# Reworked tail of the pipelined conditional-residual kernel: clamping, residual adds and hand-offs for the last tiles spread over ScalarE, VectorE and GpSimd

A Trainium2 kernel in raw Bass, reviewed for correctness before it was run.

## The reference

~~~python
import numpy as np
import jax
import jax.numpy as jnp
def _softmax(x, axis=-1):
    return jax.nn.softmax(x, axis=axis)
def _gelu(x):
    return jax.nn.gelu(x, approximate=True)
def _silu(x):
    return jax.nn.silu(x)
def _sigmoid(x):
    return jax.nn.sigmoid(x)
def _layernorm(x, axis=-1, eps=1e-05):
    m = jnp.mean(x, axis=axis, keepdims=True)
    v = jnp.var(x, axis=axis, keepdims=True)
    return (x - m) / jnp.sqrt(v + eps)
def _scatter_add(tgt, idx, src, axis=0):
    return tgt.at[idx].add(src)
def _segment_sum(src, seg, n):
    return jax.ops.segment_sum(src, seg, n)
kernel_name = 'mk_cond_resid_d2_seqx_r4_539967'
def setup_inputs(seed: int=0):
    np.random.seed(seed)
    _w = jnp.asarray
    def _rec_inputs():
        import jax
        import jax.numpy as jnp
        _rk = jax.random.key(seed)
        x = -0.000125 + 0.9999 * jax.random.normal(jax.random.fold_in(_rk, 1), (64, 64, 256), jnp.float32)
        _lenS = 64 - jax.random.randint(jax.random.fold_in(_rk, 7), (64,), 0, max(1, 64 // 4) + 1, jnp.int32)
        _lenS2 = 64 - jax.random.randint(jax.random.fold_in(_rk, 8), (64,), 0, max(1, 64 // 4) + 1, jnp.int32)
        cond_512 = 0.0061147 + 1.02565 * jax.random.normal(jax.random.fold_in(_rk, 11), (64, 128), jnp.float32)
        return (x, cond_512)
    x, cond_512 = _rec_inputs()
    def _L0_cond_setup():
        import jax, jax.numpy as jnp
        import numpy as np
        B, S, D, H, C = (8, 1024, 256, 64, 128)
        INIT_RANGE = 0.01
        key = jax.random.key(seed)
        ks = jax.random.split(key, 6)
        return {'hidden_states': jax.random.normal(ks[0], (B, S, D), dtype=jnp.float32), 'conditions': jax.random.normal(ks[1], (B, C), dtype=jnp.float32), 'down_project': jax.random.normal(ks[2], (D, H), dtype=jnp.float32) * INIT_RANGE, 'down_gamma': jax.random.normal(ks[3], (C, H), dtype=jnp.float32), 'down_beta': jnp.zeros((C, H), dtype=jnp.float32), 'up_project': jax.random.normal(ks[4], (H, D), dtype=jnp.float32) * INIT_RANGE, 'up_gamma': jax.random.normal(ks[5], (C, D), dtype=jnp.float32), 'up_beta': jnp.zeros((C, D), dtype=jnp.float32)}
    _L0_cond_all = _L0_cond_setup()
    _L0_cond_in = {k: v for k, v in _L0_cond_all.items() if k in ('down_project', 'down_gamma', 'down_beta', 'up_project', 'up_gamma', 'up_beta')}
    del _L0_cond_all
    def _L1_cond_setup():
        import jax, jax.numpy as jnp
        import numpy as np
        W_DIM = 128
        CLAMP = 256.0
        key = jax.random.key(seed)
        ks = jax.random.split(key, 6)
        B, L, C = (8, 2048, 256)
        return {'x': jax.random.normal(ks[0], (B, L, C), dtype=jnp.float32), 'w': jax.random.normal(ks[1], (B, W_DIM), dtype=jnp.float32), 'weight': jax.random.normal(ks[2], (C, C), dtype=jnp.float32), 'bias': jax.random.normal(ks[3], (C,), dtype=jnp.float32), 'affine_w': jax.random.normal(ks[4], (C, W_DIM), dtype=jnp.float32), 'affine_b': jnp.ones((C,), dtype=jnp.float32)}
    _L1_cond_all = _L1_cond_setup()
    _L1_cond_in = {k: v for k, v in _L1_cond_all.items() if k in ('weight', 'bias', 'affine_w', 'affine_b')}
    del _L1_cond_all
    return {'x': x, 'cond_512': cond_512, 'L0_cond_down_project': _L0_cond_in['down_project'], 'L0_cond_down_gamma': _L0_cond_in['down_gamma'], 'L0_cond_down_beta': _L0_cond_in['down_beta'], 'L0_cond_up_project': _L0_cond_in['up_project'], 'L0_cond_up_gamma': _L0_cond_in['up_gamma'], 'L0_cond_up_beta': _L0_cond_in['up_beta'], 'L1_cond_weight': _L1_cond_in['weight'], 'L1_cond_bias': _L1_cond_in['bias'], 'L1_cond_affine_w': _L1_cond_in['affine_w'], 'L1_cond_affine_b': _L1_cond_in['affine_b']}
def reference(x, cond_512, L0_cond_down_project, L0_cond_down_gamma, L0_cond_down_beta, L0_cond_up_project, L0_cond_up_gamma, L0_cond_up_beta, L1_cond_weight, L1_cond_bias, L1_cond_affine_w, L1_cond_affine_b):
    import jax
    import jax.numpy as jnp
    def _L0_cond_ref(hidden_states, conditions, down_project, down_gamma, down_beta, up_project, up_gamma, up_beta):
        import jax, jax.numpy as jnp
        import numpy as np
        B, S, D, H, C = (8, 1024, 256, 64, 128)
        INIT_RANGE = 0.01
        dg = conditions @ down_gamma
        db = conditions @ down_beta
        ug = conditions @ up_gamma
        ub = conditions @ up_beta
        w_down = down_project[None, :, :] * dg[:, None, :] + db[:, None, :]
        down = jnp.einsum('bsd,bdh->bsh', hidden_states, w_down)
        act = jax.nn.relu(down)
        w_up = up_project[None, :, :] * ug[:, None, :] + ub[:, None, :]
        up = jnp.einsum('bsh,bhd->bsd', act, w_up)
        return up + hidden_states
    def _L1_cond_ref(x, w, weight, bias, affine_w, affine_b):
        import jax, jax.numpy as jnp
        import numpy as np
        W_DIM = 128
        CLAMP = 256.0
        B, L, C = x.shape
        gain = 1.0 / np.sqrt(W_DIM).astype(np.float32)
        styles = w @ (affine_w * gain).T + affine_b
        ws = weight[None, :, :] * styles[:, None, :]
        dcoefs = jax.lax.rsqrt(jnp.sum(ws * ws, axis=2) + 1e-08)
        xm = x * styles[:, None, :]
        y = jnp.einsum('blc,oc->blo', xm, weight)
        y = y * dcoefs[:, None, :]
        y = jnp.clip(y + bias, -CLAMP, CLAMP)
        return y
    x = x + _L0_cond_ref(x, cond_512, L0_cond_down_project, L0_cond_down_gamma, L0_cond_down_beta, L0_cond_up_project, L0_cond_up_gamma, L0_cond_up_beta)
    x = x + _L1_cond_ref(x, cond_512, L1_cond_weight, L1_cond_bias, L1_cond_affine_w, L1_cond_affine_b)
    return x
_drawn_inputs = setup_inputs
def setup_inputs(seed=0):
    import zlib
    import numpy as np
    out = dict(_drawn_inputs(seed))
    spreads = {'L0_cond_down_beta': (0.0, 0.1),
     'L0_cond_up_beta': (0.0, 0.1),
     'L1_cond_affine_b': (1.0, 0.2)}
    factors = {'L1_cond_bias': 49.459}
    for name, (base, spread) in spreads.items():
        noise = np.random.default_rng([zlib.crc32(name.encode()), seed]).standard_normal(out[name].shape)
        drawn = base * np.exp(spread * noise) if base else spread * noise
        out[name] = jnp.asarray(drawn.astype(out[name].dtype))
    for name, factor in factors.items():
        out[name] = (out[name] * factor).astype(out[name].dtype)
    return out
~~~

## The kernel before

This version passed the check below.

~~~python
from collections import namedtuple
from contextlib import ExitStack
import concourse.bass as bass
from concourse import mybir
ALU = mybir.AluOpType
ACT = mybir.ActivationFunctionType
F32 = mybir.dt.float32
F32R = mybir.dt.float32r
P = 128
Tile = namedtuple("Tile", "n parity half")
CLAMP = 256.0
EPS = 1e-8
def bass_cond_resid(nc, x, cond, down_project, down_gamma, down_beta, up_project, up_gamma, up_beta,
                    weight, bias, affine_w, affine_b, out):
    B, S, D = x.shape
    H = down_project.shape[1]
    C = cond.shape[1]
    DC = D // P
    T = 512
    TB = T // S
    TILES = B * S // T
    TJ = T // P
    HT = T // 2
    HB = TB // 2
    GAIN = float(C) ** -0.5
    WARM = 8
    assert H == P // 2 and C == P and DC == 2 and TILES >= 8 and TILES % 2 == 0
    x_tiles = x.rearrange("b s d -> (b s) d").rearrange("(t j p) d -> t p j d", p=P, j=TJ)
    out_tiles = out.rearrange("b s d -> (b s) d").rearrange("(t j p) d -> t p j d", p=P, j=TJ)
    with ExitStack() as ctx:
        def sb(name, shape, dt=F32):
            return ctx.enter_context(nc.sbuf_tensor(name, shape, dt))
        def psum(name, shape):
            return ctx.enter_context(nc.psum_tensor(name, shape, F32))
        def sem(name):
            return ctx.enter_context(nc.semaphore(name))
        ident = sb("ident", [P, P])
        ones = sb("ones", [P, H])
        ones_r = sb("ones_r", [P, P], F32R)
        cond_sb = sb("cond_sb", [B, C])
        condT = sb("condT", [C, B])
        dp_sb = sb("dp_sb", [P, DC, H])
        dgb_sb = sb("dgb_sb", [C, 2, H])
        up_sb = sb("up_sb", [P, D])
        up_hi = sb("up_hi", [P, D], F32R)
        up_lo = sb("up_lo", [P, D], F32R)
        ugb_sb = sb("ugb_sb", [C, 2, D])
        w_sb = sb("w_sb", [P, DC, D])
        wT = sb("wT", [P, DC, D])
        wT_sq = sb("wT_sq", [P, DC, D])
        aff_sb = sb("aff_sb", [P, DC, C])
        affT = sb("affT", [C, D])
        vec_rows = sb("vec_rows", [2 * DC, P])
        vec_cols = sb("vec_cols", [P, 2 * DC])
        down_tab = sb("down_tab", [P, 2, TILES, HB])
        up_tab = sb("up_tab", [P, 2, DC, B])
        style = sb("style", [P, DC, B])
        style_sq = sb("style_sq", [P, DC, B])
        demod = sb("demod", [P, DC, B])
        dm_q = sb("dm_q", [P, DC, B])
        dm_r = sb("dm_r", [P, DC, B])
        dm_t = sb("dm_t", [P, DC, B])
        x_nat = sb("x_nat", [P, 2, TJ, D])
        xT = sb("xT", [P, 2, DC, T])
        sum_sc = sb("sum_sc", [P, HT])
        act_hl = sb("act_hl", [P, 2, T], F32R)
        act_sum = sb("act_sum", [P, T])
        off_sc = sb("off_sc", [P, DC, T])
        x2 = sb("x2", [P, TILES, DC, T])
        xm = sb("xm", [P, 2, DC, T])
        z = sb("z", [P, 2, DC, T])
        out_nat = sb("out_nat", [P, TILES, TJ, D])
        ps_io = psum("ps_io", [P, 2 * T])
        ps_down = psum("ps_down", [P, 2, HT])
        pre = ps_down[:, 0]
        ps_sum = psum("ps_sum", [P, T])
        ps_up = psum("ps_up", [P, DC, T])
        ps_y = psum("ps_y", [P, DC, T])
        x_loaded = [sem(f"x_loaded{i}") for i in range(2)]
        out_stored = sem("out_stored")
        cond_in, dp_in, dgb_in, up_in = sem("cond_in"), sem("dp_in"), sem("dgb_in"), sem("up_in")
        ugb_in, w_in, aff_in, vec_in = sem("ugb_in"), sem("w_in"), sem("aff_in"), sem("vec_in")
        zeroed, ident_ready, ones_ready = sem("zeroed"), sem("ident_ready"), sem("ones_ready")
        condT_ps, condT_sb = sem("condT_ps"), sem("condT_sb")
        dtab_ps, dtab_sb = sem("dtab_ps"), sem("dtab_sb")
        utab_ps, utab_sb = sem("utab_ps"), sem("utab_sb")
        affT_ps, affT_sb = sem("affT_ps"), sem("affT_sb")
        wT_ps, wT_sb, wsq_ready = sem("wT_ps"), sem("wT_sb"), sem("wsq_ready")
        style_ps, style_sb, ssq_ready = sem("style_ps"), sem("style_sb"), sem("ssq_ready")
        norm_ps, norm_ready, root_done, newton = sem("norm_ps"), sem("norm_ready"), sem("root_done"), sem("newton")
        up_hi_ready, up_lo_ready = sem("up_hi_ready"), sem("up_lo_ready")
        xT_ps, xT_sb, x_doubled = sem("xT_ps"), sem("xT_sb"), sem("x_doubled")
        down_ps, down_scaled, pre_ready = sem("down_ps"), sem("down_scaled"), sem("pre_ready")
        hi_ready, lo_ready = sem("hi_ready"), sem("lo_ready")
        up_ps, up_scaled, up_added, act_sum_ready = sem("up_ps"), sem("up_scaled"), sem("up_added"), sem("act_sum_ready")
        off_scaled, x2_ready, xm_ready = sem("off_scaled"), sem("x2_ready"), sem("xm_ready")
        end_off_scaled, end_x2_ready, end_xm_ready = sem("end_off_scaled"), sem("end_x2_ready"), sem("end_xm_ready")
        y_ps = [sem(f"y_ps{c}") for c in range(DC)]
        y_scaled = [sem(f"y_scaled{c}") for c in range(DC)]
        y_capped = [sem(f"y_capped{c}") for c in range(DC)]
        z_ready = [sem(f"z_ready{c}") for c in range(DC)]
        z_ps, out_ready = sem("z_ps"), sem("out_ready")
        FIRST = 3
        PAIRS = (TILES - 1 - FIRST) // 2
        LAST = TILES - 1
        assert FIRST + 2 * PAIRS == LAST
        def at(n):
            return Tile(n, n % 2, n // 2)
        def steady(eng, step):
            with eng.Fori(0, PAIRS) as pair:
                for u in range(2):
                    def tile(lag):
                        k = FIRST + u - lag
                        return Tile(2 * pair + k, k % 2, pair + k // 2)
                    step(tile)
        def wait(eng, s, count):
            if not isinstance(count, int) or count > 0:
                eng.wait_ge(s, count)
        def shared(t):
            return isinstance(t.n, int) and t.n >= TILES - 2
        def shares(t):
            return t.n - (TILES - 3)
        def per_batch(table):
            return table.unsqueeze(3).to_broadcast([P, table.shape[1], table.shape[2], S])
        def by_batch(tile):
            return tile.rearrange("p c (b s) -> p c b s", s=S)
        def chunk_by_batch(chunk):
            return chunk.rearrange("p (b s) -> p b s", s=S)
        def chunk_per_batch(table):
            return table.unsqueeze(2).to_broadcast([P, table.shape[1], S])
        def y_bank(t, c):
            if isinstance(t.n, int) and t.n == LAST:
                return ps_down[:].rearrange("p g t -> p (g t)") if c == 0 else ps_sum[:]
            return ps_y[:, c]
        block = ctx.enter_context(nc.Block())
        @block.sync
        def _(sp):
            def load(n, parity):
                wait(sp, xT_ps, n - 1)
                sp.dma_start(x_nat[:, parity], x_tiles[n]).then_inc(x_loaded[parity], 16)
            load(0, 0)
            sp.dma_start(cond_sb[:], cond).then_inc(cond_in, 16)
            sp.dma_start(dp_sb[:], down_project.rearrange("(c p) h -> p c h", p=P)).then_inc(dp_in, 16)
            sp.dma_start(dgb_sb[:, 0], down_gamma).then_inc(dgb_in, 16)
            sp.dma_start(dgb_sb[:, 1], down_beta).then_inc(dgb_in, 16)
            load(1, 1)
            with sp.Fori(1, TILES // 2) as pair:
                for parity in range(2):
                    load(2 * pair + parity, parity)
            with sp.Fori(0, LAST) as n:
                sp.wait_ge(out_ready, n + 2)
                sp.dma_start(out_tiles[n], out_nat[:, n]).then_inc(out_stored, 16)
            for part in range(2):
                sp.wait_ge(out_ready, TILES + 1 + part)
                blocks = slice(part * TJ // 2, (part + 1) * TJ // 2)
                sp.dma_start(out_tiles[LAST][:, blocks], out_nat[:, LAST, blocks]).then_inc(out_stored, 16)
            sp.wait_ge(out_stored, 16 * (TILES + 1))
        @block.scalar
        def _(act):
            act.wait_ge(condT_ps, 1)
            act.activation(condT[:], ps_sum[:, 0:B], ACT.Copy).then_inc(condT_sb, 1)
            act.sem_inc(out_ready, 1)
            def evacuate_xT(t):
                act.wait_ge(xT_ps, t.n + 1)
                wait(act, down_ps, t.n - 1)
                act.activation(xT[:, t.parity].rearrange("p c t -> p (c t)"), ps_io[:], ACT.Copy).then_inc(xT_sb, 1)
            def double(t):
                act.activation(x2[:, t.n].rearrange("p c t -> p (c t)"), ps_io[:], ACT.Copy,
                               scale=2.0).then_inc(x_doubled, 1)
            def relu_high(t):
                act.wait_ge(pre_ready, t.n + 1)
                wait(act, up_ps, t.n - 1)
                act.activation(act_hl[0:H, t.parity, 0:HT], pre[0:H], ACT.Relu)
                act.activation(act_hl[H:P, t.parity, HT:T], pre[H:P], ACT.Relu).then_inc(hi_ready, 1)
            def evacuate_sum(t):
                act.wait_ge(up_ps, t.n + 1)
                wait(act, off_scaled, t.n)
                act.activation(act_sum[:], ps_sum[:], ACT.Copy).then_inc(act_sum_ready, 1)
            def evacuate_out(t):
                act.wait_ge(z_ps, t.n + 1)
                act.activation(out_nat[:, t.n].rearrange("p j d -> p (j d)"), ps_io[:], ACT.Copy).then_inc(out_ready, 1)
            def evacuate_last(part):
                act.wait_ge(z_ps, TILES + part)
                act.activation(out_nat[:, LAST, part * TJ // 2:(part + 1) * TJ // 2].rearrange("p j d -> p (j d)"),
                               ps_io[:, part * T:(part + 1) * T], ACT.Copy).then_inc(out_ready, 1)
            def styles():
                act.wait_ge(affT_sb, 1)
                act.wait_ge(style_ps, 1)
                for c in range(DC):
                    last = act.activation(style[:, c], ps_sum[:, c * B:(c + 1) * B], ACT.Identity,
                                          bias=vec_cols[:, c:c + 1], scale=GAIN)
                last.then_inc(style_sb, 1)
            def evacuate_weight():
                act.wait_ge(wT_ps, 1)
                act.activation(wT[:].rearrange("p c o -> p (c o)"), ps_y[:, 0], ACT.Copy).then_inc(wT_sb, 1)
            def root():
                act.wait_ge(norm_ready, 1)
                act.activation(dm_t[:], dm_q[:], ACT.Sqrt).then_inc(root_done, 1)
            def demodulate(t, c):
                act.wait_ge(y_ps[c], t.n + 1)
                for b in range(TB):
                    tokens = ps_y[:, c, b * S:(b + 1) * S]
                    last = act.activation(tokens, tokens, ACT.Identity, bias=vec_cols[:, DC + c:DC + c + 1],
                                          scale=demod[:, c, bass.ds(t.n * TB + b, 1)])
                last.then_inc(y_scaled[c], 1)
            evacuate_xT(at(0))
            act.wait_ge(affT_ps, 1)
            act.activation(affT[:], ps_up[:, 1, 0:D], ACT.Copy)
            act.activation(vec_cols[:], ps_up[:, 1, D:D + 2 * DC], ACT.Copy).then_inc(affT_sb, 1)
            double(at(0))
            act.wait_ge(up_in, 32)
            act.activation(up_hi[:], up_sb[:], ACT.Copy).then_inc(up_hi_ready, 1)
            evacuate_xT(at(1))
            relu_high(at(0))
            styles()
            evacuate_weight()
            double(at(1))
            evacuate_sum(at(0))
            evacuate_xT(at(2))
            relu_high(at(1))
            root()
            double(at(2))
            evacuate_sum(at(1))
            evacuate_xT(at(3))
            relu_high(at(2))
            double(at(3))
            act.wait_ge(newton, 5)
            demodulate(at(0), 0)
            def step(tile):
                evacuate_xT(tile(-1))
                evacuate_sum(tile(1))
                relu_high(tile(0))
                double(tile(-1))
                demodulate(tile(2), 0)
                evacuate_out(tile(3))
            steady(act, step)
            evacuate_sum(at(LAST - 1))
            relu_high(at(LAST))
            demodulate(at(LAST - 2), 0)
            evacuate_sum(at(LAST))
            evacuate_out(at(LAST - 3))
            demodulate(at(LAST - 1), 0)
            demodulate(at(LAST - 1), 1)
            evacuate_out(at(LAST - 2))
            evacuate_out(at(LAST - 1))
            for part in range(2):
                evacuate_last(part)
        @block.vector
        def _(dve):
            dve.memset(ones[:], 1.0)
            dve.memset(ones_r[:].bitcast(F32), 1.0).then_inc(ones_ready, 1)
            dve.wait_ge(dtab_ps, 1)
            for g in range(2):
                for half in range(2):
                    rows = slice(half * H, (half + 1) * H)
                    src = ps_y[rows, 1, g * B:(g + 1) * B].rearrange("p (t b) -> p t b", b=TB)
                    last = dve.tensor_copy(down_tab[rows, g], src[:, :, half * HB:(half + 1) * HB])
            last.then_inc(dtab_sb, 1)
            def tables():
                dve.wait_ge(utab_ps, 1)
                dve.tensor_copy(up_tab[:].rearrange("p g c b -> p (g c b)"), ps_up[:, 0, 0:2 * DC * B]).then_inc(utab_sb, 1)
                dve.wait_ge(utab_sb, 1)
            def add_eps():
                dve.wait_ge(norm_ps, 1)
                dve.tensor_scalar(dm_q[:].rearrange("p c b -> p (c b)"), ps_y[:, 1, 0:DC * B], EPS, None,
                                  ALU.add).then_inc(norm_ready, 1)
            def demodulation():
                dve.wait_ge(root_done, 1)
                dve.reciprocal(dm_r[:], dm_t[:]).then_inc(newton, 1)
                dve.wait_ge(newton, 1)
                dve.tensor_tensor(dm_t[:], dm_r[:], dm_r[:], ALU.mult).then_inc(newton, 1)
                dve.wait_ge(newton, 2)
                dve.tensor_tensor(dm_q[:], dm_t[:], dm_q[:], ALU.mult).then_inc(newton, 1)
                dve.wait_ge(newton, 3)
                dve.tensor_scalar(dm_t[:], dm_q[:], -0.5, 1.5, ALU.mult, ALU.add).then_inc(newton, 1)
                dve.wait_ge(newton, 4)
                dve.tensor_tensor(demod[:], dm_t[:], dm_r[:], ALU.mult).then_inc(newton, 1)
                dve.wait_ge(newton, 5)
            def scale_down(t):
                dve.wait_ge(down_ps, t.n + 1)
                wait(dve, pre_ready, t.n)
                for g, scaled in ((1, sum_sc[:]), (0, pre)):
                    tab = down_tab[:, g, t.n, :].unsqueeze(2).to_broadcast([P, HB, S])
                    last = dve.tensor_tensor(scaled.rearrange("p (b s) -> p b s", s=S),
                                             ps_down[:, g].rearrange("p (b s) -> p b s", s=S), tab, ALU.mult)
                last.then_inc(down_scaled, 1)
            def sum_down(t):
                dve.wait_ge(down_scaled, t.n + 1)
                dve.tensor_tensor(pre, pre, sum_sc[:], ALU.add).then_inc(pre_ready, 1)
            def relu_low(t):
                dve.wait_ge(hi_ready, t.n + 1)
                dve.scalar_tensor_tensor(out=act_hl[H:P, t.parity, 0:HT], in0=pre[0:H], scalar=0.0,
                                         in1=act_hl[0:H, t.parity, 0:HT].bitcast(F32), op0=ALU.max, op1=ALU.subtract)
                dve.scalar_tensor_tensor(out=act_hl[0:H, t.parity, HT:T], in0=pre[H:P], scalar=0.0,
                                         in1=act_hl[H:P, t.parity, HT:T].bitcast(F32), op0=ALU.max,
                                         op1=ALU.subtract).then_inc(lo_ready, 1)
            def scale_up(t):
                dve.wait_ge(up_ps, t.n + 1)
                dve.tensor_tensor(by_batch(ps_up[:]), by_batch(ps_up[:]), per_batch(up_tab[:, 0, :, bass.ds(t.n * TB, TB)]),
                                  ALU.mult).then_inc(up_scaled, 1)
            def add_up(t):
                dve.wait_ge(up_scaled, t.n + 1)
                dve.wait_ge(x_doubled, t.n + 1)
                dve.tensor_tensor(x2[:, t.n], ps_up[:], x2[:, t.n], ALU.add).then_inc(up_added, 1)
            def offset_share(t):
                dve.wait_ge(act_sum_ready, t.n + 1)
                dve.tensor_tensor(chunk_by_batch(ps_sum[:]), chunk_by_batch(ps_sum[:]),
                                  chunk_per_batch(up_tab[:, 1, 1, t.n * TB:(t.n + 1) * TB]),
                                  ALU.mult).then_inc(end_off_scaled, 1)
            def add_share(t):
                dve.wait_ge(end_off_scaled, shares(t))
                dve.wait_ge(up_added, t.n + 1)
                dve.tensor_tensor(x2[:, t.n, 1], ps_sum[:], x2[:, t.n, 1], ALU.add).then_inc(end_x2_ready, 1)
            def modulate_share(t):
                dve.wait_ge(end_x2_ready, shares(t))
                wait(dve, y_ps[DC - 1], t.n - 1)
                dve.tensor_tensor(chunk_by_batch(xm[:, t.parity, 1]), chunk_by_batch(x2[:, t.n, 1]),
                                  chunk_per_batch(style[:, 1, t.n * TB:(t.n + 1) * TB]),
                                  ALU.mult).then_inc(end_xm_ready, 1)
            def demodulate(t, c):
                dve.wait_ge(y_ps[c], t.n + 1)
                tokens = chunk_by_batch(y_bank(t, c))
                dve.tensor_tensor(tokens, tokens, chunk_per_batch(demod[:, c, bass.ds(t.n * TB, TB)]),
                                  ALU.mult).then_inc(y_scaled[c], 1)
            def cap(t, c, biased):
                dve.wait_ge(y_scaled[c], t.n + 1)
                dve.tensor_scalar(y_bank(t, c), y_bank(t, c), 0.0 if biased else vec_cols[:, DC + c:DC + c + 1], CLAMP,
                                  ALU.add, ALU.min).then_inc(y_capped[c], 1)
            def finish(t, c):
                dve.wait_ge(y_capped[c], t.n + 1)
                dve.scalar_tensor_tensor(out=z[:, t.parity, c], in0=y_bank(t, c), scalar=-CLAMP, in1=x2[:, t.n, c],
                                         op0=ALU.max, op1=ALU.add).then_inc(z_ready[c], 1)
            def last_chunk():
                c = DC - 1
                dve.wait_ge(y_ps[c], TILES)
                halves = [slice(part * HT, (part + 1) * HT) for part in range(2)]
                for part in range(2):
                    tokens = chunk_by_batch(y_bank(at(LAST), c)[:, halves[part]])
                    first = LAST * TB + part * HB
                    dve.tensor_tensor(tokens, tokens, chunk_per_batch(demod[:, c, first:first + HB]),
                                      ALU.mult).then_inc(y_scaled[c], 1)
                for part in range(2):
                    tokens = y_bank(at(LAST), c)[:, halves[part]]
                    dve.wait_ge(y_scaled[c], TILES + part)
                    dve.tensor_scalar(tokens, tokens, vec_cols[:, DC + c:DC + c + 1], CLAMP, ALU.add,
                                      ALU.min).then_inc(y_capped[c], 1)
                for part in range(2):
                    dve.wait_ge(y_capped[c], TILES + part)
                    dve.scalar_tensor_tensor(out=z[:, LAST % 2, c, halves[part]],
                                             in0=y_bank(at(LAST), c)[:, halves[part]], scalar=-CLAMP,
                                             in1=x2[:, LAST, c, halves[part]], op0=ALU.max,
                                             op1=ALU.add).then_inc(z_ready[c], 1)
            dve.wait_ge(dtab_sb, 1)
            scale_down(at(0))
            sum_down(at(0))
            tables()
            relu_low(at(0))
            scale_up(at(0))
            add_up(at(0))
            scale_down(at(1))
            sum_down(at(1))
            add_eps()
            relu_low(at(1))
            demodulation()
            scale_up(at(1))
            add_up(at(1))
            scale_down(at(2))
            sum_down(at(2))
            relu_low(at(2))
            demodulate(at(0), 1)
            cap(at(0), 0, biased=True)
            cap(at(0), 1, biased=False)
            finish(at(0), 0)
            def step(tile):
                scale_down(tile(0))
                finish(tile(3), 1)
                sum_down(tile(0))
                scale_up(tile(1))
                add_up(tile(1))
                relu_low(tile(0))
                demodulate(tile(2), 1)
                cap(tile(2), 0, biased=True)
                cap(tile(2), 1, biased=False)
                finish(tile(2), 0)
            steady(dve, step)
            scale_down(at(LAST))
            finish(at(LAST - 3), 1)
            sum_down(at(LAST))
            scale_up(at(LAST - 1))
            offset_share(at(LAST - 1))
            add_up(at(LAST - 1))
            relu_low(at(LAST))
            add_share(at(LAST - 1))
            cap(at(LAST - 2), 0, biased=True)
            modulate_share(at(LAST - 1))
            finish(at(LAST - 2), 0)
            demodulate(at(LAST - 2), 1)
            cap(at(LAST - 2), 1, biased=False)
            finish(at(LAST - 2), 1)
            scale_up(at(LAST))
            offset_share(at(LAST))
            add_up(at(LAST))
            add_share(at(LAST))
            modulate_share(at(LAST))
            cap(at(LAST - 1), 0, biased=True)
            cap(at(LAST - 1), 1, biased=True)
            finish(at(LAST - 1), 0)
            finish(at(LAST - 1), 1)
            demodulate(at(LAST), 0)
            cap(at(LAST), 0, biased=False)
            finish(at(LAST), 0)
            last_chunk()
        @block.gpsimd
        def _(pool):
            pool.memset(ident[:], 0.0).then_inc(zeroed, 1)
            pool.wait_ge(zeroed, 1)
            pool.affine_select(out=ident[:], in_=ident[:], compare_op=ALU.not_equal, fill=1.0, base=0,
                               pattern=[[-1, P]], channel_multiplier=1).then_inc(ident_ready, 1)
            pool.dma_start(aff_sb[:], affine_w.rearrange("(c p) w -> p c w", p=P)).then_inc(aff_in, 16)
            pool.dma_start(vec_rows[0:DC], affine_b.rearrange("(c p) -> c p", p=P)).then_inc(vec_in, 16)
            pool.dma_start(vec_rows[DC:2 * DC], bias.rearrange("(c p) -> c p", p=P)).then_inc(vec_in, 16)
            pool.dma_start(up_sb[0:H, :], up_project).then_inc(up_in, 16)
            pool.dma_start(up_sb[H:P, :], up_project).then_inc(up_in, 16)
            pool.dma_start(ugb_sb[:, 0], up_gamma).then_inc(ugb_in, 16)
            pool.dma_start(ugb_sb[:, 1], up_beta).then_inc(ugb_in, 16)
            pool.dma_start(w_sb[:], weight.rearrange("(o p) c -> p o c", p=P)).then_inc(w_in, 16)
            def share(t):
                return 1 if shared(t) else DC
            def weights():
                pool.wait_ge(up_hi_ready, 1)
                pool.tensor_tensor(up_lo[:], up_sb[:], up_hi[:].bitcast(F32), ALU.subtract).then_inc(up_lo_ready, 1)
                pool.wait_ge(style_sb, 1)
                pool.tensor_tensor(style_sq[:], style[:], style[:], ALU.mult).then_inc(ssq_ready, 1)
                pool.wait_ge(wT_sb, 1)
                pool.tensor_tensor(wT_sq[:], wT[:], wT[:], ALU.mult).then_inc(wsq_ready, 1)
                pool.wait_ge(utab_sb, 1)
            def offset(t):
                pool.wait_ge(act_sum_ready, t.n + 1)
                wait(pool, x2_ready, t.n)
                chunks = share(t)
                sums = by_batch(act_sum[:].unsqueeze(1).to_broadcast([P, chunks, T]))
                pool.tensor_tensor(by_batch(off_sc[:, 0:chunks]), sums,
                                   per_batch(up_tab[:, 1, 0:chunks, bass.ds(t.n * TB, TB)]),
                                   ALU.mult).then_inc(off_scaled, 1)
                pool.wait_ge(off_scaled, t.n + 1)
                pool.wait_ge(up_added, t.n + 1)
                pool.tensor_tensor(x2[:, t.n, 0:chunks], x2[:, t.n, 0:chunks], off_sc[:, 0:chunks],
                                   ALU.add).then_inc(x2_ready, 1)
            def modulate(t):
                pool.wait_ge(x2_ready, t.n + 1)
                wait(pool, y_ps[DC - 1], t.n - 1)
                chunks = share(t)
                pool.tensor_tensor(by_batch(xm[:, t.parity, 0:chunks]), by_batch(x2[:, t.n, 0:chunks]),
                                   per_batch(style[:, 0:chunks, bass.ds(t.n * TB, TB)]), ALU.mult).then_inc(xm_ready, 1)
            weights()
            for n in range(FIRST - 1):
                offset(at(n))
                modulate(at(n))
            def step(tile):
                offset(tile(1))
                modulate(tile(1))
            steady(pool, step)
            for n in range(LAST - 1, TILES):
                offset(at(n))
                modulate(at(n))
        @block.tensor
        def _(pe):
            def transpose_in(t):
                pe.wait_ge(x_loaded[t.parity], 16 * (t.half + 1))
                wait(pe, x_doubled, t.n)
                wait(pe, out_ready, t.n - 3)
                for c in range(DC):
                    for j in range(TJ):
                        last = pe.transpose(ps_io[:, c * T + j * P:c * T + (j + 1) * P],
                                            x_nat[:, t.parity, j, c * P:(c + 1) * P], ident[:])
                last.then_inc(xT_ps, 1)
            def down(t):
                pe.wait_ge(xT_sb, t.n + 1)
                wait(pe, hi_ready, t.n)
                wait(pe, lo_ready, t.n)
                for g in range(2):
                    for c in range(DC):
                        for half in range(2):
                            last = pe.matmul(ps_down[half * H:(half + 1) * H, g],
                                             dp_sb[:, c] if g == 0 else ones[:],
                                             xT[:, t.parity, c, half * HT:(half + 1) * HT],
                                             start=(c == 0), stop=(c == DC - 1))
                last.then_inc(down_ps, 1)
            def up(t):
                pe.wait_ge(hi_ready, t.n + 1)
                pe.wait_ge(lo_ready, t.n + 1)
                wait(pe, up_added, t.n)
                wait(pe, act_sum_ready, t.n)
                for c in range(DC):
                    pe.matmul(ps_up[:, c], up_hi[:, c * P:(c + 1) * P], act_hl[:, t.parity], start=True, stop=False)
                    pe.matmul(ps_up[:, c], up_lo[:, c * P:(c + 1) * P], act_hl[:, t.parity], start=False, stop=True)
                if shared(t) and shares(t) > 1:
                    pe.wait_ge(end_x2_ready, shares(t) - 1)
                pe.matmul(ps_sum[:], ones_r[:], act_hl[:, t.parity], start=True, stop=True).then_inc(up_ps, 1)
            def linear(t, o):
                if not isinstance(t.n, int) or t.n < LAST:
                    wait(pe, z_ready[o], t.n)
                elif o == 1:
                    pe.wait_ge(end_x2_ready, shares(t))
                for i, c in enumerate(reversed(range(DC)) if shared(t) else range(DC)):
                    if c == 0:
                        pe.wait_ge(xm_ready, t.n + 1)
                    elif shared(t):
                        pe.wait_ge(end_xm_ready, shares(t))
                    last = pe.matmul(y_bank(t, o), wT[:, c, o * P:(o + 1) * P], xm[:, t.parity, c],
                                     start=(i == 0), stop=(i == DC - 1))
                last.then_inc(y_ps[o], 1)
            def transpose_out(t):
                pe.wait_ge(x_doubled, min(t.n + 5, TILES) if isinstance(t.n, int) else t.n + 5)
                pe.wait_ge(out_ready, t.n + 1)
                for c in range(DC):
                    pe.wait_ge(z_ready[c], t.n + 1)
                    for j in range(TJ):
                        last = pe.transpose(ps_io[:, j * D + c * P:j * D + (c + 1) * P],
                                            z[:, t.parity, c, j * P:(j + 1) * P], ident[:])
                last.then_inc(z_ps, 1)
            def transpose_last():
                pe.wait_ge(out_ready, LAST + 1)
                pe.wait_ge(z_ready[0], TILES)
                for part in range(2):
                    pe.wait_ge(z_ready[1], TILES + part)
                    for c in range(DC):
                        for j in range(part * TJ // 2, (part + 1) * TJ // 2):
                            last = pe.transpose(ps_io[:, j * D + c * P:j * D + (c + 1) * P],
                                                z[:, LAST % 2, c, j * P:(j + 1) * P], ident[:])
                    last.then_inc(z_ps, 1)
            def keep_busy(count, bank):
                for _ in range(count):
                    pe.matmul(bank[:, 0:P], ident[:], ident[:], start=True, stop=True)
            pe.wait_ge(ident_ready, 1)
            keep_busy(WARM, ps_y[:, 0])
            pe.wait_ge(cond_in, 16)
            pe.transpose(ps_sum[:, 0:B], cond_sb[:], ident[0:B, 0:B]).then_inc(condT_ps, 1)
            transpose_in(at(0))
            pe.wait_ge(condT_sb, 1)
            pe.wait_ge(dgb_in, 32)
            for g in range(2):
                for half in range(2):
                    last = pe.matmul(ps_y[half * H:(half + 1) * H, 1, g * B:(g + 1) * B], dgb_sb[:, g], condT[:],
                                     start=True, stop=True)
            last.then_inc(dtab_ps, 1)
            pe.wait_ge(aff_in, 16)
            pe.wait_ge(vec_in, 32)
            for c in range(DC):
                pe.transpose(ps_up[:, 1, c * P:(c + 1) * P], aff_sb[:, c], ident[:])
            pe.transpose(ps_up[:, 1, D:D + 2 * DC], vec_rows[:], ident[0:2 * DC, 0:2 * DC]).then_inc(affT_ps, 1)
            def tables():
                pe.wait_ge(ugb_in, 32)
                for g in range(2):
                    for c in range(DC):
                        last = pe.matmul(ps_up[:, 0, (g * DC + c) * B:(g * DC + c + 1) * B],
                                         ugb_sb[:, g, c * P:(c + 1) * P], condT[:], start=True, stop=True)
                last.then_inc(utab_ps, 1)
                pe.wait_ge(affT_sb, 1)
                for c in range(DC):
                    last = pe.matmul(ps_sum[:, c * B:(c + 1) * B], affT[:, c * P:(c + 1) * P], condT[:],
                                     start=True, stop=True)
                last.then_inc(style_ps, 1)
            def transpose_weight():
                pe.wait_ge(w_in, 16)
                for c in range(DC):
                    for o in range(DC):
                        last = pe.transpose(ps_y[:, 0, c * D + o * P:c * D + (o + 1) * P],
                                            w_sb[:, o, c * P:(c + 1) * P], ident[:])
                last.then_inc(wT_ps, 1)
            def norms():
                pe.wait_ge(wsq_ready, 1)
                pe.wait_ge(ssq_ready, 1)
                pe.wait_ge(dtab_sb, 1)
                for o in range(DC):
                    for c in range(DC):
                        last = pe.matmul(ps_y[:, 1, o * B:(o + 1) * B], wT_sq[:, c, o * P:(o + 1) * P],
                                         style_sq[:, c], start=(c == 0), stop=(c == DC - 1))
                last.then_inc(norm_ps, 1)
            pe.wait_ge(dp_in, 16)
            pe.wait_ge(ones_ready, 1)
            down(at(0))
            transpose_in(at(1))
            tables()
            transpose_weight()
            pe.wait_ge(up_lo_ready, 1)
            pe.wait_ge(utab_sb, 1)
            pe.wait_ge(style_sb, 1)
            up(at(0))
            down(at(1))
            transpose_in(at(2))
            norms()
            pe.wait_ge(wT_sb, 1)
            keep_busy(6, ps_y[:, 0])
            up(at(1))
            down(at(2))
            transpose_in(at(3))
            pe.wait_ge(norm_ready, 1)
            for o in range(DC):
                linear(at(0), o)
            def step(tile):
                down(tile(0))
                transpose_in(tile(-1))
                up(tile(1))
                for o in range(DC):
                    linear(tile(2), o)
                transpose_out(tile(3))
            steady(pe, step)
            down(at(LAST))
            up(at(LAST - 1))
            for o in range(DC):
                linear(at(LAST - 2), o)
            up(at(LAST))
            transpose_out(at(LAST - 3))
            for o in range(DC):
                linear(at(LAST - 1), o)
            transpose_out(at(LAST - 2))
            for o in range(DC):
                linear(at(LAST), o)
            transpose_out(at(LAST - 1))
            transpose_last()
_INS = ['x', 'cond_512', 'L0_cond_down_project', 'L0_cond_down_gamma', 'L0_cond_down_beta', 'L0_cond_up_project',
        'L0_cond_up_gamma', 'L0_cond_up_beta', 'L1_cond_weight', 'L1_cond_bias', 'L1_cond_affine_w',
        'L1_cond_affine_b']
_OUTS = [((64, 64, 256), 'float32')]
def kernel(**inputs):
    import numpy as _np
    import concourse.bacc as _bacc
    from concourse import mybir as _mybir
    from concourse.bass_utils import run_bass_kernel_spmd as _run
    nc = _bacc.Bacc("TRN2", target_bir_lowering=False, num_devices=1)
    arrays, args = {}, []
    for name in _INS:
        a = _np.ascontiguousarray(inputs[name])
        arrays[f"in_{name}_dram"] = a
        args.append(nc.dram_tensor(f"in_{name}_dram", a.shape, _mybir.dt.from_np(a.dtype), kind="ExternalInput").ap())
    for i, (shape, dtype) in enumerate(_OUTS):
        dt = _mybir.dt.from_np(_np.dtype(dtype))
        args.append(nc.dram_tensor(f"out_{i}_dram", shape, dt, kind="ExternalOutput").ap())
    bass_cond_resid(nc, *args)
    r = _run(nc, [arrays], core_ids=[0])
    return r.results[0]["out_0_dram"]
~~~

## The change

The change relieves VectorE in the pipeline's tail. For tiles LAST-2 and LAST-1, ScalarE now demodulates both chunks with the bias included, and VectorE does a single clamp from PSUM into `z` (`clip`). GpSimd then adds the residual `x2` in SBUF (`add_x2`). Because `clip` already empties the PSUM bank, the next `linear` waits on `y_capped` instead of `z_ready`. The GpSimd `offset` is split so that a residual add fits between its two halves.

~~~diff
--- before.py
+++ after.py
@@ -236,8 +236,9 @@
             steady(act, step)
             evacuate_sum(at(LAST - 1))
             relu_high(at(LAST))
             demodulate(at(LAST - 2), 0)
+            demodulate(at(LAST - 2), 1)
             evacuate_sum(at(LAST))
             evacuate_out(at(LAST - 3))
             demodulate(at(LAST - 1), 0)
             demodulate(at(LAST - 1), 1)
@@ -329,8 +330,12 @@
             def finish(t, c):
                 dve.wait_ge(y_capped[c], t.n + 1)
                 dve.scalar_tensor_tensor(out=z[:, t.parity, c], in0=y_bank(t, c), scalar=-CLAMP, in1=x2[:, t.n, c],
                                          op0=ALU.max, op1=ALU.add).then_inc(z_ready[c], 1)
+            def clip(t, c):
+                dve.wait_ge(y_scaled[c], t.n + 1)
+                wait(dve, z_ps, t.n - 1)
+                dve.tensor_scalar(z[:, t.parity, c], y_bank(t, c), CLAMP, -CLAMP, ALU.min, ALU.max).then_inc(y_capped[c], 1)
             def last_chunk():
                 c = DC - 1
                 dve.wait_ge(y_ps[c], TILES)
                 halves = [slice(part * HT, (part + 1) * HT) for part in range(2)]
@@ -390,23 +395,18 @@
             offset_share(at(LAST - 1))
             add_up(at(LAST - 1))
             relu_low(at(LAST))
             add_share(at(LAST - 1))
-            cap(at(LAST - 2), 0, biased=True)
+            clip(at(LAST - 2), 0)
             modulate_share(at(LAST - 1))
-            finish(at(LAST - 2), 0)
-            demodulate(at(LAST - 2), 1)
-            cap(at(LAST - 2), 1, biased=False)
-            finish(at(LAST - 2), 1)
             scale_up(at(LAST))
+            clip(at(LAST - 2), 1)
             offset_share(at(LAST))
             add_up(at(LAST))
             add_share(at(LAST))
             modulate_share(at(LAST))
-            cap(at(LAST - 1), 0, biased=True)
-            cap(at(LAST - 1), 1, biased=True)
-            finish(at(LAST - 1), 0)
-            finish(at(LAST - 1), 1)
+            clip(at(LAST - 1), 0)
+            clip(at(LAST - 1), 1)
             demodulate(at(LAST), 0)
             cap(at(LAST), 0, biased=False)
             finish(at(LAST), 0)
             last_chunk()
@@ -433,20 +433,25 @@
                 pool.tensor_tensor(style_sq[:], style[:], style[:], ALU.mult).then_inc(ssq_ready, 1)
                 pool.wait_ge(wT_sb, 1)
                 pool.tensor_tensor(wT_sq[:], wT[:], wT[:], ALU.mult).then_inc(wsq_ready, 1)
                 pool.wait_ge(utab_sb, 1)
-            def offset(t):
+            def offset_scale(t):
                 pool.wait_ge(act_sum_ready, t.n + 1)
                 wait(pool, x2_ready, t.n)
                 chunks = share(t)
                 sums = by_batch(act_sum[:].unsqueeze(1).to_broadcast([P, chunks, T]))
                 pool.tensor_tensor(by_batch(off_sc[:, 0:chunks]), sums,
                                    per_batch(up_tab[:, 1, 0:chunks, bass.ds(t.n * TB, TB)]),
                                    ALU.mult).then_inc(off_scaled, 1)
+            def offset_add(t):
+                chunks = share(t)
                 pool.wait_ge(off_scaled, t.n + 1)
                 pool.wait_ge(up_added, t.n + 1)
                 pool.tensor_tensor(x2[:, t.n, 0:chunks], x2[:, t.n, 0:chunks], off_sc[:, 0:chunks],
                                    ALU.add).then_inc(x2_ready, 1)
+            def offset(t):
+                offset_scale(t)
+                offset_add(t)
             def modulate(t):
                 pool.wait_ge(x2_ready, t.n + 1)
                 wait(pool, y_ps[DC - 1], t.n - 1)
                 chunks = share(t)
@@ -459,11 +464,20 @@
             def step(tile):
                 offset(tile(1))
                 modulate(tile(1))
             steady(pool, step)
-            for n in range(LAST - 1, TILES):
-                offset(at(n))
-                modulate(at(n))
+            def add_x2(t, c):
+                pool.wait_ge(y_capped[c], t.n + 1)
+                pool.tensor_tensor(z[:, t.parity, c], z[:, t.parity, c], x2[:, t.n, c], ALU.add).then_inc(z_ready[c], 1)
+            offset(at(LAST - 1))
+            modulate(at(LAST - 1))
+            add_x2(at(LAST - 2), 0)
+            offset_scale(at(LAST))
+            add_x2(at(LAST - 2), 1)
+            offset_add(at(LAST))
+            modulate(at(LAST))
+            for c in range(DC):
+                add_x2(at(LAST - 1), c)
         @block.tensor
         def _(pe):
             def transpose_in(t):
                 pe.wait_ge(x_loaded[t.parity], 16 * (t.half + 1))
@@ -497,9 +511,11 @@
                 if shared(t) and shares(t) > 1:
                     pe.wait_ge(end_x2_ready, shares(t) - 1)
                 pe.matmul(ps_sum[:], ones_r[:], act_hl[:, t.parity], start=True, stop=True).then_inc(up_ps, 1)
             def linear(t, o):
-                if not isinstance(t.n, int) or t.n < LAST:
+                if isinstance(t.n, int) and t.n == LAST - 1:
+                    pe.wait_ge(y_capped[o], t.n)
+                elif not isinstance(t.n, int) or t.n < LAST:
                     wait(pe, z_ready[o], t.n)
                 elif o == 1:
                     pe.wait_ge(end_x2_ready, shares(t))
                 for i, c in enumerate(reversed(range(DC)) if shared(t) else range(DC)):
~~~

## The check

The check is the build for the chip, then a run in the instruction-level simulator with its race detector on. The run must end, and the outputs must be finite and agree with the reference within bounds. The ways it can end:

A. it passes
B. a data race: two accesses to the same memory (SBUF, PSUM or DRAM) that nothing orders, a PSUM bank conflict among them
C. a semaphore race: a wait that different increments can meet, or an increment or clear that is not ordered with a wait and can change what the wait sees
D. deadlock or hang: instructions wait on each other for ever, whether the build finds the cycle, the simulator stops, or the run times out
E. NaN or inf turns up in an output or on the way
F. wrong values: finite, but they differ from the reference by more than the check allows
G. a read of memory that was never written or still holds another tile's data, or an access out of bounds
H. the build refuses the kernel: no space, an operand or instruction that the hardware rules do not allow, or a check of the builder such as low-precision accumulation
I. the chip stops the program with an error

## The review, before the run

With the given shapes TILES=8, LAST=7, TB=8, FIRST=3, PAIRS=2. The steady loops finish `finish(4,0)`, `offset(5)`, `modulate(5)`, `transpose_out(3)` and `evacuate_out(3)`. Only the tail differs.

**PSUM banks `ps_y[:, c]`.**
- `linear(5,1)` writes bank 1 after `z_ready[1]>=5`, which is `finish(4,1)`.
- ScalarE `demodulate(5,1)` waits `y_ps[1]>=6`. `clip(5,1)` waits `y_scaled[1]>=6`.
- `linear(6,o)` waits `y_capped[o]>=6`: five `cap` increments plus one `clip`. `clip` is the last reader, so the shorter wait is sufficient.
- Tile 7 uses `ps_down` and `ps_sum`, guarded as before. No two engines meet in a bank.

**`z`.**
- `clip(5,c)` waits `z_ps>=4` (`transpose_out(3)` done). `clip(6,c)` waits `z_ps>=5` (`transpose_out(4)` done). Both match the parity reuse.
- `add_x2` waits `y_capped[c]>=t.n+1`, so it follows `clip`.
- `finish(7,0)` overwrites parity 1 only after `linear(7,0)`, which follows `transpose_out(5)` on PE. Safe.

**`x2`, `off_sc`, `act_sum`, `xm`.**
- `add_x2(6,1)` reads a chunk that VectorE wrote in `add_share(6)`. `clip(6,1)` comes after VectorE's own `end_x2_ready>=1` wait, so `y_capped[1]>=7` covers it.
- `offset_scale(7)` waits `x2_ready>=7`, so `off_sc` is free. `evacuate_sum(7)` waits `off_scaled>=7`.
- `modulate(7)` waits `y_ps[1]>=6`, so `xm` parity 1 is free.

**`y_scaled[1]`.** VectorE makes 1 to 5, ScalarE 6 and 7, VectorE 8 and 9. ScalarE's sixth is behind `linear(5,1)` and `z_ready[1]>=5`. VectorE's eighth is behind `clip(6,1)`'s wait for 7. Ordered.

**`z_ready[c]`, the least trusted place.** It now has two producers. For c=0, VectorE makes 1 to 5, GpSimd 6 and 7 (`add_x2(5,0)`, `add_x2(6,0)`), and VectorE 8 (`finish(7,0)`).
- The hand-over from 5 to 6 is ordered: `add_x2(5,0)` ← `clip(5,0)` ← ScalarE ← `linear(5,0)` ← `z_ready[0]>=5`.
- The hand-over from 7 to 8 needs `add_x2(6,0)` before `finish(7,0)`. `finish(7,0)` waits `y_capped[0]>=8`, then back through `y_scaled[0]>=8` to `y_ps[0]>=8`.
- `linear(7,0)` takes neither branch with a `z_ready` or `y_capped` wait. It needs `xm_ready>=8` and `end_xm_ready>=2`.
- GpSimd's `modulate(7)` supplies `xm_ready` 8 and comes before `add_x2(6,0)` in GpSimd's program.
- `transpose_out(5)`, earlier on PE, proves only `z_ready>=6`. VectorE waits on nothing after `add_x2(6,0)`.

So two increments on different engines are unordered when the count is 6. PE's `transpose_out(6)` waits `z_ready[0]>=7`, and `finish(7,0)` can satisfy that while `add_x2(6,0)` is still adding into `z[:, 0, 0]`.

`linear(7,0)` precedes `transpose_out(6)` on PE, so nothing holds `finish(7,0)` behind that wait. Chunk 1 has the same defect: `last_chunk` increments `z_ready[1]` after `y_ps[1]>=8`, unordered with `add_x2(6,1)`.

In likely timing the GpSimd add wins. The Trainium skill's GPSIMD Engine Reference puts a two-input op near 2.5 cycles per element, so about 1.1 µs for 512. VectorE still has three passes after `linear(7,0)`. Values would then be right, but a detector that judges order rather than timing should object. The older tail kept VectorE's shares on separate `end_*` semaphores, which avoids this mixing.

**Deadlock.** `clip(5,0)` needs only ScalarE `demodulate(5,0)`. `up(7)` needs `add_share(6)`, which precedes the clips. GpSimd `offset_scale(7)` needs `evacuate_sum(7)`, which needs `up(7)` and `off_scaled>=7`. `transpose_out(5)` needs both tile 5 adds and `evacuate_out(4)`. No cycle. Final counts are z_ready[0]=8 and z_ready[1]=9, as `transpose_last` needs.

**Numerics and legality.** ScalarE's demodulation includes the bias, so `clip` rightly adds none. min, max, then add of `x2` matches the reference. In the tail, GpSimd touches only SBUF, all FP32, with full partitions.

Chances: A 15%, B 6%, C 73%, D 2%, E 0.5%, F 1.5%, G 0.5%, H 1%, I 0.5%.

Forecast: C.

## The result

The version failed with a semaphore race.

~~~text
SemaphoreRace: DVE (I-680) increments semaphore 158:z_ready0 from 7 to 8 and is not ordered after PE (I-1186)'s wait for it >= 7, which can be met by Pool (I-823) (incremented it to 7) and also by this update: on hardware the wait may pass after either.
~~~

## The repair

A later version passed the same check. Against the failing version:

~~~diff
--- before.py
+++ after.py
@@ -99,6 +99,7 @@
         y_scaled = [sem(f"y_scaled{c}") for c in range(DC)]
         y_capped = [sem(f"y_capped{c}") for c in range(DC)]
         z_ready = [sem(f"z_ready{c}") for c in range(DC)]
+        last_z_ready = [sem(f"last_z_ready{c}") for c in range(DC)]
         z_ps, out_ready = sem("z_ps"), sem("out_ready")
         FIRST = 3
         PAIRS = (TILES - 1 - FIRST) // 2
@@ -327,10 +328,10 @@
                 dve.wait_ge(y_scaled[c], t.n + 1)
                 dve.tensor_scalar(y_bank(t, c), y_bank(t, c), 0.0 if biased else vec_cols[:, DC + c:DC + c + 1], CLAMP,
                                   ALU.add, ALU.min).then_inc(y_capped[c], 1)
-            def finish(t, c):
+            def finish(t, c, done):
                 dve.wait_ge(y_capped[c], t.n + 1)
                 dve.scalar_tensor_tensor(out=z[:, t.parity, c], in0=y_bank(t, c), scalar=-CLAMP, in1=x2[:, t.n, c],
-                                         op0=ALU.max, op1=ALU.add).then_inc(z_ready[c], 1)
+                                         op0=ALU.max, op1=ALU.add).then_inc(done, 1)
             def clip(t, c):
                 dve.wait_ge(y_scaled[c], t.n + 1)
                 wait(dve, z_ps, t.n - 1)
@@ -354,7 +355,7 @@
                     dve.scalar_tensor_tensor(out=z[:, LAST % 2, c, halves[part]],
                                              in0=y_bank(at(LAST), c)[:, halves[part]], scalar=-CLAMP,
                                              in1=x2[:, LAST, c, halves[part]], op0=ALU.max,
-                                             op1=ALU.add).then_inc(z_ready[c], 1)
+                                             op1=ALU.add).then_inc(last_z_ready[c], 1)
             dve.wait_ge(dtab_sb, 1)
             scale_down(at(0))
             sum_down(at(0))
@@ -375,10 +376,10 @@
             demodulate(at(0), 1)
             cap(at(0), 0, biased=True)
             cap(at(0), 1, biased=False)
-            finish(at(0), 0)
+            finish(at(0), 0, z_ready[0])
             def step(tile):
                 scale_down(tile(0))
-                finish(tile(3), 1)
+                finish(tile(3), 1, z_ready[1])
                 sum_down(tile(0))
                 scale_up(tile(1))
                 add_up(tile(1))
@@ -386,10 +387,10 @@
                 demodulate(tile(2), 1)
                 cap(tile(2), 0, biased=True)
                 cap(tile(2), 1, biased=False)
-                finish(tile(2), 0)
+                finish(tile(2), 0, z_ready[0])
             steady(dve, step)
             scale_down(at(LAST))
-            finish(at(LAST - 3), 1)
+            finish(at(LAST - 3), 1, z_ready[1])
             sum_down(at(LAST))
             scale_up(at(LAST - 1))
             offset_share(at(LAST - 1))
@@ -408,7 +409,7 @@
             clip(at(LAST - 1), 1)
             demodulate(at(LAST), 0)
             cap(at(LAST), 0, biased=False)
-            finish(at(LAST), 0)
+            finish(at(LAST), 0, last_z_ready[0])
             last_chunk()
         @block.gpsimd
         def _(pool):
@@ -537,9 +538,9 @@
                 last.then_inc(z_ps, 1)
             def transpose_last():
                 pe.wait_ge(out_ready, LAST + 1)
-                pe.wait_ge(z_ready[0], TILES)
+                pe.wait_ge(last_z_ready[0], 1)
                 for part in range(2):
-                    pe.wait_ge(z_ready[1], TILES + part)
+                    pe.wait_ge(last_z_ready[1], 1 + part)
                     for c in range(DC):
                         for j in range(part * TJ // 2, (part + 1) * TJ // 2):
                             last = pe.transpose(ps_io[:, j * D + c * P:j * D + (c + 1) * P],
~~~

## Which parts matter

Each of these was run through the same check:

- only the part of the repair at lines 102 to 102 (from `z_ps, out_ready = sem("z_ps"), sem("out_ready")`) of the failing version: failed with a semaphore race, as before
- the repair without its part at lines 357 to 357 (from `op1=ALU.add).then_inc(z_ready[c], 1)`) of the failing version: failed with a semaphore race, as before

## Why

With `x` of shape (64, 64, 256) and T = 512 there are eight tiles, so LAST is 7. The change gives `z_ready[c]` two producing engines. For chunk 0, VectorE's `finish` raises it to 5 for tiles 0 to 4. GpSimd's `add_x2` raises it to 6 and 7 for tiles 5 and 6. VectorE's `finish(at(LAST), 0)` then raises it to 8.

The wait for 7 is `pe.wait_ge(z_ready[c], t.n + 1)` in `transpose_out(at(LAST - 1))`. It is meant to mean that GpSimd's add for tile 6 is done. These are the tool's three parties: the PE wait, the Pool update to 7 and the DVE update from 7 to 8.

Nothing orders the DVE update after the other two:

- `finish(at(LAST), 0)` waits for `y_capped[0]` at 8, which goes back to `y_ps[0]` at 8, raised by `linear(at(LAST), 0)`.
- On PE, that `linear` stands before `transpose_out(at(LAST - 1))`, so its completion does not show that the wait has passed.
- It uses another bank and waits on neither `z_ready` nor `y_capped`. It needs `xm_ready` at 8, which `modulate(at(LAST))` supplies. On GpSimd that instruction stands before `add_x2(at(LAST - 1), 0)`.

VectorE can therefore reach its increment with the count at 6. PE's wait for 7 would then pass while GpSimd is still adding into `z[:, 0, 0]`.

The earlier hand-over, from VectorE's 5 to GpSimd's 6, is safe. `linear(at(LAST - 2), o)` has already waited for `z_ready[o]` at 5, and GpSimd's sixth increment depends on that matmul. In the version before the change, VectorE made every increment of `z_ready[c]` in program order, so no two engines could meet one wait on it.

The repair moves tile 7 to a separate semaphore. Four places do the work:

- the declaration of `last_z_ready`;
- `finish(at(LAST), 0, last_z_ready[0])`;
- `op1=ALU.add).then_inc(last_z_ready[c], 1)` in `last_chunk`;
- the two waits in `transpose_last`, now for 1 and for `1 + part`.

`z_ready[c]` then ends at 7, and only `add_x2(at(LAST - 1), c)` can supply the seventh. VectorE is the only producer of `last_z_ready`. This is a cure, because the wait for 7 can now be met only by the data it protects. The added `done` parameter lets one `finish` serve both semaphores. The four calls that pass `z_ready` keep their old behaviour.

The partial runs agree. The declaration alone changes no increment and failed as before. The repair without the `last_chunk` part also failed with a semaphore race. There VectorE no longer touches `z_ready[0]` after its fifth increment, so chunk 1 is the likely place: `last_chunk` raises `z_ready[1]` while `transpose_out(at(LAST - 1))` waits for 7. That run's message is not printed, so its semaphore is an inference. The part at `finish(at(LAST), 0, ...)` and the `transpose_last` part were not left out singly (not run).

## On a chip

It could do harm: if VectorE's increment landed first, PE could transpose tile 6 of `z` before the residual was fully added, and the output could then be wrong. The code shows this ordering is open, but the Trainium skill's GPSIMD Engine Reference, at about 2.5 cycles per element for two inputs, suggests that GpSimd's 512-element add is likely to finish before VectorE ends its three passes on tile 7. No chip run is shown.

## The review in hindsight

The review was right. The deciding step was to list the producers of `z_ready[c]` by engine and count, then test each change of engine separately. It closed the hand-over from 5 to 6 with the wait in `linear`. It then found that the hand-over from 7 to 8 has no such line, because `linear(7,0)` "takes neither branch with a `z_ready` or `y_capped` wait".

It also placed `linear(7,0)` before `transpose_out(6)` on PE, and `modulate(7)` before `add_x2(6,0)` on GpSimd. Together these leave VectorE's increment free of both. The three parties and the counts match the tool's message. It kept the timing estimate apart from the ordering question and so did not take a likely-correct value for a pass. Its remark that chunk 1 has the same defect fits the run that left out the `last_chunk` part.

## What to carry to other kernels

When part of a chain moves to another engine, list who makes each increment of every semaphore that the moved work signals. At each change of producer, look for a line that holds the later engine's increment until the earlier one has landed or its waiter has passed. A stage that uses another bank and so skips the usual wait, as the last `linear` does here, can remove the ordering that held for earlier tiles. If there is no such line, a separate semaphore for the increments after the hand-over passed here, and leaving the ones in `last_chunk` on the old semaphore still failed.
